# A change to a kernel

A Trainium2 kernel in Tile for eight cores. Each change is traced through the code before it is run; then its result is given, and at the end why.

## The kernel

This version passes the check below.

~~~python
import concourse.bass as bass
import concourse.tile as tile
from concourse import mybir
from concourse.libnrt import PhysicalAddress, get_dma_mask_from_physical, logical_to_physical_core_id
from concourse.masks import make_identity
BF = mybir.dt.bfloat16
F32 = mybir.dt.float32
F16 = mybir.dt.float16
ACT = mybir.ActivationFunctionType
ALU = mybir.AluOpType
AX = mybir.AxisListType
EPS = 1e-5
QD = 64
def input_shard_spec():
    return {
        "x": ("core_a", ("core_b", "hbm"), None),
        "ctx_4096": ("core_a", ("core_b", "hbm"), None),
        "L0_attn_Wq": (("core_b", "hbm"), None, None),
        "L0_ffn_expert_w": (("core_b", "hbm"), None),
    }
def chip(arm):
    rank = arm.logical % 8
    phys = [logical_to_physical_core_id(arm.logical - rank + r, arm.node_id_4, trn_type="TRN2") for r in range(8)]
    return rank, arm.pa.phys, phys
def send(cc, arm, dst, src, sem, done):
    rank, me, phys = chip(arm)
    mask = get_dma_mask_from_physical(me, me)
    dsts = [bass.Dst(dst, write_sem=sem.sem)]
    for r in (rank ^ 2, rank ^ 3, rank ^ 1):
        pa = PhysicalAddress.from_phys(phys[r])
        assert get_dma_mask_from_physical(me, phys[r]) == mask
        dsts.append(bass.Dst(dst, rid=pa.rid, pnc=pa.pnc, write_sem=sem.sem))
    cc.remote_dma_fused([bass.RemoteDMATransfer(dma_engine_mask=mask, srcs=[src], dsts=dsts)], local_sem=done)
    return bin(mask).count("1")
def kernel(tc: tile.TileContext, ins: dict, outs: list) -> None:
    nc = tc.nc
    pid = nc.partition_id()
    with (
        nc.allow_low_precision("bf16 activations"),
        tc.sbuf_pool(name="w", bufs=1) as wp,
        tc.sbuf_pool(name="p", bufs=2) as pp,
        tc.psum_pool(name="ps", bufs=1) as ps,
    ):
        gath = wp.tile([128, 8, 2, 512], BF, name="gath")
        wqs = [wp.tile([128, 8, QD], BF, name="wqs%d" % i) for i in range(4)]
        c16 = [wp.tile([128, 4, 1026], F16, name="c16_%d" % i) for i in range(2)]
        em = wp.tile([128, 4, 1024], BF, name="emall")
        order = (1, 2, 3, 4, 5, 6, 7)
        halves = {1: (12, 13), 2: (14, 17), 3: (2, 3), 4: (4, 7)}
        o_d = outs[0].rearrange("b s n -> (b s) n")
        with tc.collective(replica_groups=[list(range(8))], shared_outs=[gath[:]] + [t[:] for t in wqs + c16 + [em]], sems=18) as cc:
            with tc.manual_schedule():
                fin = body(tc, nc, cc, ins, wp, pp, ps, wqs, c16, em)
            for arm in tc.SwitchCoreId([mybir.EngineType.Pool], n=256):
                rank, me, phys = chip(arm)
                cc.wait_inc(cc.sems[9], 16, block_collective=True)
                def put(to, slot, src, sem):
                    pa = PhysicalAddress.from_phys(phys[to])
                    mask = get_dma_mask_from_physical(me, phys[to])
                    cc.remote_dma(slot, src, remote_sem=cc.sems[sem], pid=pa.pnc, routing_id=pa.rid, dma_engine_mask=mask)
                def got(frm, slot, sem):
                    n = bin(get_dma_mask_from_physical(phys[frm], me)).count("1")
                    cc.wait_inc(cc.sems[sem], n, acquire=[slot])
                whole = {5: 5, 6: 15, 7: 6}
                if rank == 0:
                    for r in order:
                        if r in halves:
                            for h in (1, 0):
                                got(r, gath[:, r, h, :], halves[r][1 - h])
                        else:
                            got(5 if r == 7 else r, gath[:, r, :, :], whole[r])
                elif rank in halves:
                    for h in (1, 0):
                        put(0, gath[:, rank, h, :], fin[:, h], halves[rank][1 - h])
                elif rank == 7:
                    put(5, gath[:, 7, :, :], fin, 6)
                else:
                    put(0, gath[:, rank, :, :], fin, whole[rank])
                    if rank == 5:
                        got(7, gath[:, 7, :, :], 6)
                        put(0, gath[:, 7, :, :], gath[:, 7, :, :], 6)
        o_h = o_d.rearrange("t (h n) -> t h n", h=2)
        with tc.If(pid == 0):
            for r, n, h in ((0, 1, 1), (0, 1, 0), (1, 1, 1), (1, 1, 0), (2, 2, 1), (4, 1, 1), (2, 1, 0), (4, 1, 0), (5, 1, None), (3, 1, 0), (6, 1, None), (7, 1, None)):
                to = o_h[128 * r:128 * r + 128 * n].rearrange("(r p) h n -> p r h n", p=128)
                src = gath[:, r:r + n] if r else fin.rearrange("p (r h) n -> p r h n", r=1)
                if h is not None:
                    to, src = to[:, :, h, :], src[:, :, h, :]
                nc.sync.dma_start(out=to, in_=src)
def body(tc, nc, cc, ins, wp, pp, ps, wqs, c16, em_all):
    pe, dve, act, pool, sp = nc.tensor, nc.vector, nc.scalar, nc.gpsimd, nc.sync
    def W(shape, dt, name):
        return wp.tile(shape, dt, name=name)
    def small(n, name, dt=F32):
        return wp.tile([128, n], dt, name=name)
    def bank(tag, shape=(128, 512), dt=F32, name=None):
        return ps.tile(list(shape), dt, name=name or "ps_" + tag, tag=tag, bufs={"A": 2, "S": 2, "M": 2}.get(tag, 1))
    xs = W([128, 1024], BF, "xs")
    wq = W([128, 2, 1024], BF, "wq")
    wq_mine = [W([128, 2, QD], BF, "wq_mine%d" % i) for i in range(4)]
    wk = W([128, 8, 256], BF, "wk")
    wv = W([128, 8, 256], BF, "wv")
    cx = W([128, 2, 1024], BF, "cx")
    cq = W([128, 2, 1026], F16, "cq")
    fc1 = W([128, 8, 512], BF, "fc1")
    gate = W([128, 8, 8], BF, "gate")
    up = W([128, 8, 2048], BF, "up")
    ew = W([128, 512], BF, "ew")
    down = W([128, 16, 1024], BF, "down")
    fc2 = W([128, 4, 1024], BF, "fc2")
    rows = W([128, 1536], BF, "rows")
    sc = W([128, 4], BF, "sc")
    warm = W([128, 128], BF, "warm")
    ident = W([128, 128], BF, "ident")
    make_identity(nc, ident[:])
    dve.memset(warm[:], 0.0)
    row0 = W([128, 128], BF, "row0")
    dve.memset(row0[:], 0.0)
    dve.memset(row0[0:1, :], 1.0)
    row4 = W([128, 128], BF, "row4")
    dve.memset(row4[:], 0.0)
    dve.memset(row4[0:4, :], 1.0)
    dve.memset(sc[:], 0.0)
    dve.memset(rows[:, 0:1536], 0.0)
    ident16 = W([128, 128], F16, "ident16")
    ones = W([128, 128], BF, "ones")
    pool.memset(ones[:], 1.0)
    eps = W([128, 1], F32, "eps")
    dve.memset(eps[:], EPS)
    dve.tensor_copy(ident16[:], ident[:])
    act.preload_act_table_set("natural_log_exp_and_others")
    for i, n in enumerate(("L0_xattn_x1_scale", "L0_xattn_x1_zp", "L0_xattn_x2_scale", "L0_xattn_x2_zp")):
        (act if i < 2 else pool).dma_start(out=sc[0:1, i:i + 1], in_=ins[n].rearrange("(o n) -> o n", o=1))
    def row(name, at, n):
        src = ins[name]
        src = src.rearrange("(o d) h -> o (d h)", o=1) if len(src.shape) == 2 else src.rearrange("(o n) -> o n", o=1)
        sp.dma_start(out=rows[0:1, at:at + n], in_=src)
    kt = lambda w: w.rearrange("(k p) n -> p k n", p=128)
    kv = lambda w: w.rearrange("(k p) d g -> p k (d g)", p=128)
    wq_f = wq[:].rearrange("p a n -> p (a n)")
    wqp = [wq_f[:, 2 * a:2 * b].rearrange("p (a n) -> p a n", a=2) for a, b in ((0, 512), (512, 768), (768, 1024))]
    w4 = [w.rearrange("p a (c r) -> p a c r", r=4) for w in wqp]
    def wq_load(i):
        a = (0, 512, 768)[i]
        sp.dma_start(out=wqp[i], in_=kv(ins["L0_attn_Wq"])[:, :, a:a + (512, 256, 256)[i]])
    wq_load(0)
    wq_load(1)
    sp.dma_start(out=xs[:], in_=ins["x"][0])
    def wk_load(lo, hi):
        sp.dma_start(out=wk[:, lo:hi, :], in_=kv(ins["L0_attn_Wk"])[:, lo:hi, :])
    wk_load(0, 4)
    wk_load(4, 6)
    row("L0_attn_bk", 1024, 256)
    bq_d = ins["L0_attn_bq"].rearrange("d h -> (d h)")
    sp.dma_start(out=rows[0:4, 0:1021], in_=bass.AP(tensor=bq_d.tensor, offset=bq_d.offset, ap=[[1, 4], [1, 1021]]))
    wk_load(6, 8)
    row("L0_attn_bv", 1280, 256)
    junk = bank("A", name="junk")
    for _ in range(20):
        pe.matmul(junk[:, 0:128], lhsT=warm[:], rhs=warm[:], start=True, stop=True)
    def wq_sum(i):
        n = 128 if i else 64
        t = bank("AS"[i < 2], (128, 128), name="wsum")
        for r in range(4):
            rhs = w4[i][:, :, :, r] if i else w4[i][:, 1, :, r]
            pe.matmul(t[:], lhsT=ident[:], rhs=rhs, start=(r == 0), stop=(r == 3))
        if i:
            act.copy(wq_mine[i + 1][:].rearrange("p a n -> p (a n)"), t[:])
        else:
            for j in range(2):
                act.copy(wq_mine[j][:, 1, :], t[:, QD * j:QD * j + QD])
                dve.tensor_reduce(wq_mine[j][:, 0, :], w4[0][:, 0, QD * j:QD * j + QD, :], axis=AX.X, op=ALU.add)
    wq_sem = (12, 13, 14, 17)
    def wq_send(parts, then=None):
        for arm in tc.SwitchCoreId([mybir.EngineType.Pool], n=256):
            rank = arm.logical % 8
            for i in parts:
                n = send(cc, arm, wqs[i][:, 2 * (rank % 4):2 * (rank % 4) + 2, :], wq_mine[i][:], cc.sems[wq_sem[i]], cc.sems[9])
                cc.wait_inc(cc.sems[9], n, acquire_for_writing=[wq_mine[i][:]])
            if then:
                then()
        for i in parts:
            cc.wait_inc(cc.sems[wq_sem[i]], 64, acquire=[wqs[i][:]])
    wq_sum(0)
    wq_sum(1)
    xr = small(256, "xr")
    xs4 = xs[:].rearrange("p (c r) -> p c r", r=4)
    wq_send((0,), lambda: pool.memset(wq_f[0:1, 1536:1537], 0.0))
    pool.tensor_tensor(out=xr[:, 128:256], in0=xs4[:, 128:256, 0], in1=xs4[:, 128:256, 1], op=ALU.add)
    wq_send((1, 2))
    wq_load(2)
    sp.dma_start(out=ew[:], in_=ins["L0_ffn_expert_w"][:, :])
    sp.dma_start(out=wv[:], in_=kv(ins["L0_attn_Wv"]))
    def filler(n, tile_):
        for _ in range(n):
            pe.matmul(tile_, lhsT=warm[:], rhs=warm[:], start=True, stop=True)
    filler(3, junk[:, 0:128])
    xT = W([128, 8, 128], BF, "t_x")
    for c, b in enumerate("TVMM"):
        tp = bank(b, (128, 2, 128), BF, "tp_x")
        for k in range(2):
            pe.transpose(tp[:, k, :], xs[:, 256 * c + 128 * k:256 * c + 128 * k + 128], ident[:])
        (act.copy if c % 2 else dve.tensor_copy)(xT[:, 2 * c:2 * c + 2, :], tp[:])
    dve.tensor_reduce(xr[:, 0:128], xs4[:, 0:128, :], axis=AX.X, op=ALU.add)
    for r in (2, 3):
        pool.tensor_tensor(out=xr[:, 128:256], in0=xr[:, 128:256], in1=xs4[:, 128:256, r], op=ALU.add)
    for i in range(2):
        sp.dma_start(out=cx[:, i, :], in_=kt(ins["ctx_4096"][0])[:, i, :])
    up_d = kt(ins["L0_ffn_up_w"])
    k_sb = W([128, 32, 8], BF, "k_sb")
    q_sb = W([128, 32, 8], BF, "q_sb")
    v_sb = W([128, 8, 32], BF, "v_sb")
    bq4 = rows[:, 0:1024].rearrange("p (c r) -> p r c", r=4)[:, 0, :]
    def bias(ts, b, start):
        for t, n, m in ts:
            pe.matmul(t[:], lhsT=row0[:], rhs=rows[:, b + n:b + m], start=start, stop=False)
    def kv_proj(ts, w, ks, start=True):
        for k in ks:
            for t, n, m in ts:
                pe.matmul(t[:], lhsT=xT[:, k, :], rhs=w[:, k, n:m], start=(start and k == 0), stop=(k == 7))
    def q_proj(tag, i):
        c = slice(QD * i, QD * i + QD)
        t = bank(tag, (128, QD), name="q_ps")
        pe.matmul(t[:], lhsT=row4[:], rhs=bq4[:, c], start=True, stop=False)
        for k in range(8):
            pe.matmul(t[:], lhsT=xT[:, k, :], rhs=wqs[i][:, k, :], start=False, stop=(k == 7))
        act.copy(q_sb[:].rearrange("p d g -> p (d g)")[:, c], t[:])
    kp = [(bank("A", (128, 160), name="k_ps"), 0, 160), (bank("T", (128, 96), name="k_ps"), 160, 256)]
    kv_proj(kp, wk, range(4))
    scp = bank("V", (128, 4), name="scp")
    pe.matmul(scp[:], lhsT=row0[:], rhs=sc[:], start=True, stop=True)
    scf = small(4, "scf")
    dve.tensor_copy(scf[:], scp[:])
    rs = small(4, "rs")
    dve.reciprocal(rs[:], scf[:])
    offs = small(4, "offs")
    dve.tensor_scalar(out=offs[:], in0=scf[:], scalar1=1024.0, scalar2=None, op0=ALU.add)
    kv_proj(kp, wk, (4, 5))
    bias(kp, 1024, False)
    kv_proj(kp, wk, (6, 7))
    for (t, n, m), copy in zip(kp, (dve.tensor_copy, act.copy)):
        copy(k_sb[:].rearrange("p e g -> p (e g)")[:, n:m], t[:])
    q_proj("A", 0)
    q_proj("S", 1)
    q_proj("S", 2)
    y1 = [bank("M", name="y1") for _ in range(2)]
    for h in range(2):
        pe.matmul(y1[h][:], lhsT=ident[:], rhs=xs[:, 512 * h:512 * h + 512], start=True, stop=True)
    wq_sum(2)
    vp = [(bank("A", (128, 256), name="v_ps"), 0, 256)]
    bias(vp, 1280, True)
    ewT = wq[:, 0, 0:512].rearrange("p (m k) -> p m k", m=4)
    ewp = bank("V", (128, 4, 128), BF, "ewp")
    for m in range(4):
        pe.transpose(ewp[:, m, :], ew[:, 128 * m:128 * m + 128], ident[:])
    act.copy(ewT, ewp[:])
    noff = small(1, "noff")
    act.activation(noff[:], offs[:, 1:2], ACT.Copy, scale=-1.0)
    noff2 = small(1, "noff2")
    act.activation(noff2[:], offs[:, 3:4], ACT.Copy, scale=-1.0)
    lnrs = small(1, "lnrs")
    act.activation(lnrs[:], rs[:, 0:1], ACT.Ln)
    s1 = small(5, "s1")
    s2 = small(5, "s2")
    DV = GV = 6
    p1s, ss, p2s, avs = {}, {}, {}, {}
    def P1(q, dv=DV):
        p1s[q] = p1 = pp.tile([128, 8, 32, 8], BF, name="p1", tag="p1", bufs=3)
        for eng, lo, hi in ((dve, 0, dv), (pool, dv, 8)):
            n = hi - lo
            eng.tensor_tensor(
                out=p1[:, lo:hi],
                in0=q_sb[:, 8 * q + lo:8 * q + hi, None, :].broadcast_to([128, n, 32, 8]),
                in1=k_sb[:, None, :, :].broadcast_to([128, n, 32, 8]),
                op=ALU.mult,
            )
    def S(q, mid=None):
        ss[q] = s = bank("S", (128, 8, 32), name="s")
        for g in range(8):
            if g == 4 and mid:
                mid()
            pe.matmul(s[:].rearrange("p d e -> p (d e)"), lhsT=ident[:], rhs=p1s[q][:, :, :, g].rearrange("p d e -> p (d e)"), start=(g == 0), stop=(g == 7))
    nms = {}
    def NM(q):
        nms[q] = nm = pp.tile([128, 8], BF, name="nm", tag="nm")
        dve.tensor_reduce(nm[:], ss[q][:], axis=AX.X, op=ALU.max, negate=True)
    def MX(q):
        s = ss[q]
        pe.matmul(s[:], lhsT=ident[:], rhs=nms[q][:, :, None].broadcast_to([128, 8, 32]), start=False, stop=True, skip_group_check=True)
    def EX(q):
        p2s[q] = p2 = pp.tile([128, 9, 8, 32], BF, name="p2", tag="p2", bufs=3)
        act.activation(p2[:, 8], ss[q][:], ACT.Exp, scale=float(1.0 / 32 ** 0.5))
    def P2(q, parts=1):
        p2 = p2s[q]
        w = 32 // parts
        for c in range(parts):
            es = slice(w * c, w * c + w)
            for eng, lo, hi in ((pool, GV, 8), (dve, 0, GV)):
                n = hi - lo
                eng.tensor_tensor(
                    out=p2[:, lo:hi, :, es],
                    in0=p2[:, 8:9, :, es].broadcast_to([128, n, 8, w]),
                    in1=v_sb[:, lo:hi, None, es].broadcast_to([128, n, 8, w]),
                    op=ALU.mult,
                )
    def AV(q, mid=None, at=12):
        avs[q] = av = bank("VT"[q % 2], (128, 8, 9), name="av")
        for e in range(32):
            if e == at and mid:
                mid()
            pe.matmul(av[:], lhsT=ident[:], rhs=p2s[q][:, :, :, e].rearrange("p g d -> p d g"), start=(e == 0), stop=(e == 31))
    ats = {}
    sa = small(4, "sa")
    def AT1(q):
        av = avs[q]
        rc = pp.tile([128, 8], F32, name="rc", tag="rc")
        dve.reciprocal(rc[:], av[:, :, 8])
        ats[q] = at = pp.tile([128, 8, 8], BF, name="at", tag="at")
        dve.scalar_tensor_tensor(
            out=at[:], in0=av[:, :, 0:8], scalar=1.0, in1=rc[:, :, None].broadcast_to([128, 8, 8]),
            op0=ALU.mult, op1=ALU.mult, accum_out=sa[:, q:q + 1],
        )
    def MO(q):
        at = ats[q]
        atf = at[:].rearrange("p d g -> p (d g)")
        wt = pp.tile([128, 64], F32, name="wt", tag="wt")
        dve.scalar_tensor_tensor(out=wt[:], in0=xr[:, 64 * q:64 * q + 64], scalar=0.5, in1=atf, op0=ALU.mult, op1=ALU.add)
        dve.scalar_tensor_tensor(out=s1[:, q + 1:q + 2], in0=sa[:, q:q + 1], scalar=4 / 1024.0, in1=s1[:, q:q + 1], op0=ALU.mult, op1=ALU.add)
        wj = pp.tile([128, 64], F32, name="wj", tag="wj")
        dve.tensor_tensor_reduce(
            out=wj[:], in0=atf, in1=wt[:], scale=4 / 1024.0, scalar=s2[:, q:q + 1],
            op0=ALU.mult, op1=ALU.add, accum_out=s2[:, q + 1:q + 2],
        )
    def AT2(q):
        at = ats[q]
        h, c = q // 2, 256 * (q % 2)
        pe.matmul(
            y1[h][:, c:c + 256], lhsT=ident[:],
            rhs=at[:].rearrange("p d g -> p (d g)")[:, :, None].broadcast_to([128, 64, 4]),
            start=False, stop=True, skip_group_check=True,
        )
    csum = small(2, "csum")
    def CC(k):
        dve.tensor_scalar(out=cx[:, k, :], in0=cx[:, k, :], scalar1=lo[:], scalar2=hi[:], op0=ALU.max, op1=ALU.min)
    def CA(k):
        act.activation(cq[:, k, 0:1024], cx[:, k, :], ACT.Identity, bias=offs[:, 3:4], scale=rs[:, 2:3], accum_out=csum[:, k:k + 1])
        act.activation(cq[:, k, 1024:1025], csum[:, k:k + 1], ACT.Identity, bias=noff2[:], scale=1.0 / 1024)
    def CS(k, then):
        for arm in tc.SwitchCoreId([mybir.EngineType.Pool], n=256):
            n = send(cc, arm, c16[k][:, arm.logical % 4, :], cq[:, k, :], cc.sems[10 + k], cc.sems[9])
            then()
            cc.wait_inc(cc.sems[9], n, acquire_for_writing=[cq[:, k, :]])
        cc.wait_inc(cc.sems[10 + k], 64, acquire=[c16[k][:]])
    def mx(q):
        if q not in nms:
            NM(q)
        MX(q)
        EX(q)
    P1(0, 7)
    wq_send((3,), lambda: pool.memset(fc2[0:1, 0, 0:1], 0.0))
    sp.dma_start(out=fc2[:], in_=kt(ins["L0_ffn_fc2_w"]))
    bet = W([128, 1024], BF, "bet")
    sp.dma_start(out=bet[:], in_=ins["L0_ffn_ln_beta"][:].partition_broadcast(128))
    P1(1)
    lo = small(1, "lo")
    dve.scalar_tensor_tensor(out=lo[:], in0=scf[:, 3:4], scalar=-1.0, in1=scf[:, 2:3], op0=ALU.mult, op1=ALU.mult)
    S(0)
    P1(2)
    hi = small(1, "hi")
    dve.scalar_tensor_tensor(out=hi[:], in0=scf[:, 2:3], scalar=255.0, in1=lo[:], op0=ALU.mult, op1=ALU.add)
    kv_proj(vp, wv, range(8), False)
    act.copy(v_sb[:], vp[0][0][:].rearrange("p (e g) -> p g e", g=8))
    mx(0)
    q_proj("A", 3)
    CC(0)
    CC(1)
    dve.memset(cq[:, :, 1025:1026], 1.0)
    S(1)
    P2(0)
    CA(0)
    CS(0, lambda: pool.memset(fc1[0:1, 0, 0:1], 0.0))
    sp.dma_start(out=fc1[:], in_=kt(ins["L0_ffn_fc1_w"]))
    sp.dma_start(out=gate[:], in_=kt(ins["L0_ffn_gate_w"]))
    def mid():
        mx(1)
    S(2, mid=mid)
    P1(3)
    NM(2)
    AV(0)
    P2(1)
    CA(1)
    mx(2)
    sq = wk[:, 0:4, :].rearrange("p a b -> p (a b)")
    act.activation(sq[:, 0:256], xr[:], ACT.Copy, scale=1 / 1024.0, accum_out=s1[:, 0:1])
    sx = small(1, "sx")
    act.activation(sq, xs[:], ACT.Square, scale=1 / 32.0, accum_out=sx[:])
    act.activation(s2[:, 0:1], sx[:], ACT.Identity, bias=eps[:])
    AT1(0)
    S(3)
    CS(1, lambda: pool.memset(up[0:1, 0, 0:1], 0.0))
    for c in range(4):
        sp.dma_start(out=up[:, :, 512 * c:512 * c + 512], in_=up_d[:, :, 512 * c:512 * c + 512])
    gam = W([128, 1024], BF, "gam")
    sp.dma_start(out=gam[:], in_=ins["L0_ffn_ln_gamma"][:].partition_broadcast(128))
    P2(2)
    AV(1, mid=lambda: mx(3), at=26)
    AT2(0)
    s12 = small(1, "s12")
    dve.tensor_tensor(out=s12[:], in0=scf[:, 0:1], in1=scf[:, 2:3], op=ALU.mult)
    ns12 = small(1, "ns12")
    dve.tensor_scalar(out=ns12[:], in0=s12[:], scalar1=-1.0, scalar2=None, op0=ALU.mult)
    MO(0)
    ns12z = small(1, "ns12z")
    dve.tensor_tensor(out=ns12z[:], in0=ns12[:], in1=offs[:, 3:4], op=ALU.mult)
    AT1(1)
    P2(3, 2)
    AV(2, mid=lambda: AT2(1), at=20)
    y01 = W([128, 512], F32, "y01")
    act.copy(y01[:], y1[0][:])
    AT1(2)
    MO(1)
    MO(2)
    AV(3, mid=lambda: AT2(2), at=26)
    AT1(3)
    MO(3)
    emp = [bank("A", name="emp") for _ in range(2)]
    def em_mm(h, ms):
        for m in ms:
            pe.matmul(emp[h][:], lhsT=ewT[:, m, :], rhs=fc2[:, m, 512 * h:512 * h + 512], start=(m == 0), stop=(m == 3))
    em_mm(0, range(3))
    AT2(3)
    em_mm(0, (3,))
    em_mm(1, range(4))
    junk = bank("V", name="junk2")
    filler(6, junk[:, 0:128])
    def ln_rstd(var, bias, name):
        l = small(1, name + "_l")
        act.activation(l[:], var, ACT.Ln, bias=bias)
        r = small(1, name + "_r")
        act.activation(r[:], l[:], ACT.Exp, scale=-0.5)
        return r
    mean1 = s1[:, 4:5]
    mm = small(1, "mm")
    act.activation(mm[:], sa[:, 3:4], ACT.Square, bias=s1[:, 3:4], scale=4 / 1024.0)
    l1 = small(1, "l1")
    act.activation(l1[:], mm[:], ACT.Ln, bias=s2[:, 4:5], scale=-1.0)
    qa = small(1, "qa")
    act.activation(qa[:], l1[:], ACT.Exp, scale=-0.5, bias=lnrs[:])
    qb = small(1, "qb")
    dve.scalar_tensor_tensor(out=qb[:], in0=mean1, scalar=qa[:], in1=offs[:, 1:2], op0=ALU.mult, op1=ALU.subtract, reverse1=True)
    q1 = W([128, 1024], F16, "q1")
    def qclamp(cs):
        z = q1[:, cs]
        dve.tensor_scalar(out=z, in0=z, scalar1=1024.0, scalar2=1279.0, op0=ALU.max, op1=ALU.min)
    qt = [slice(256 * c, 256 * c + 256) for c in range(4)]
    q1T = W([128, 8, 128], F16, "q1T")
    qtp = [bank(t, (128, 2, 128), F16, "tp_q1") for t in "SVST"]
    def qtr(c):
        for j in range(2):
            pe.transpose(qtp[c][:, j, :], q1[:, 256 * c + 128 * j:256 * c + 128 * j + 128], ident16[:])
    def qevac(c):
        to, frm = q1T[:, 2 * c:2 * c + 2, :], qtp[c][:]
        if c % 2:
            dve.tensor_scalar(out=to, in0=frm, scalar1=offs[:, 1:2], scalar2=None, op0=ALU.subtract)
        else:
            act.activation(to, frm, ACT.Identity, bias=noff[:])
    for c in (2, 3):
        act.activation(q1[:, qt[c]], y1[1][:, 256 * c - 512:256 * c - 256], ACT.Identity, bias=qb[:], scale=qa[:])
    for c, eng in ((0, dve), (1, pool)):
        eng.tensor_scalar(out=q1[:, qt[c]], in0=y01[:, qt[c]], scalar1=qa[:], scalar2=qb[:], op0=ALU.mult, op1=ALU.add)
    for c in range(4):
        qclamp(qt[c])
        qtr(c)
    for c in range(4):
        qevac(c)
    em_mine = wq[:, 1, :]
    for h in range(2):
        act.copy(em_mine[:, 512 * h:512 * h + 512], emp[h][:])
    for arm in tc.SwitchCoreId([mybir.EngineType.Pool], n=256):
        send(cc, arm, em_all[:, arm.logical % 4, :], em_mine, cc.sems[16], cc.sems[9])
        pool.memset(down[0:1, 0, 0:1], 0.0)
        pool.memset(down[0:1, 0, 512:513], 0.0)
    cc.wait_inc(cc.sems[16], 64, acquire=[em_all[:]])
    dn_d = kt(ins["L0_ffn_down_w"])
    for c in range(2):
        sp.dma_start(out=down[:, 8 * c:8 * c + 8, 0:512], in_=dn_d[:, 8 * c:8 * c + 8, 0:512])
    for n in (512, 768):
        sp.dma_start(out=down[:, :, n:n + 256], in_=dn_d[:, :, n:n + 256])
    x1n = fc2[:, 2, :]
    xa = small(1, "xa")
    dve.tensor_tensor(out=xa[:], in0=qa[:], in1=scf[:, 0:1], op=ALU.mult)
    xo = small(1, "xo")
    dve.tensor_scalar(out=xo[:], in0=mean1, scalar1=xa[:], scalar2=-1.0, op0=ALU.mult, op1=ALU.mult)
    o = [bank("S", name="o0"), bank("S", (128, 256), name="o1"), bank("A", (128, 256), name="o2")]
    ocols = [slice(0, 512), slice(512, 768), slice(768, 1024)]
    x2 = wk[:, 0:4, :].rearrange("p a b -> p (a b)")
    x2T = W([128, 8, 128], BF, "x2T")
    def xmm(i, ks):
        for k in ks:
            pe.matmul(o[i][:], lhsT=q1T[:, k, :], rhs=c16[k % 2][:, k // 2, ocols[i]], start=(k == 0), stop=(k == 7))
    def xout(i):
        dve.scalar_tensor_tensor(out=x2[:, ocols[i]], in0=o[i][:], scalar=s12[:], in1=x1n[:, ocols[i]], op0=ALU.mult, op1=ALU.add)
    om = bank("V", (128, 2), name="om")
    tps = [bank(t, (128, 4, 128), BF, "tp_x2") for t in "TV"]
    def tpx(ks):
        for k in ks:
            pe.transpose(tps[k // 4][:, k % 4, :], x2[:, 128 * k:128 * k + 128], ident[:])
    def tevac(eng, a, b):
        t = tps[a // 4][:, a % 4:a % 4 + b - a, :]
        (act.copy if eng is act else dve.tensor_copy)(x2T[:, a:b, :], t)
    xmm(0, range(2))
    for k in range(8):
        pe.matmul(om[:], lhsT=q1T[:, k, :], rhs=c16[k % 2][:, k // 2, 1024:1026], start=(k == 0), stop=(k == 7))
    xmm(0, range(2, 8))
    xmm(1, range(8))
    xp = small(1, "xp")
    dve.tensor_scalar(out=xp[:], in0=om[:, 0:1], scalar1=ns12[:], scalar2=xo[:], op0=ALU.mult, op1=ALU.add)
    xq = small(1, "xq")
    dve.scalar_tensor_tensor(out=xq[:], in0=om[:, 1:2], scalar=ns12z[:], in1=xp[:], op0=ALU.mult, op1=ALU.add)
    act.activation(x1n[:, 0:512], y1[0][:], ACT.Identity, bias=xq[:], scale=xa[:])
    dve.tensor_scalar(out=x1n[:, 512:1024], in0=y1[1][:], scalar1=xa[:], scalar2=xq[:], op0=ALU.mult, op1=ALU.add)
    st2 = W([128, 2, 6], F32, "st2")
    lat = bank("A", (128, 4, 128), name="lat")
    def fc1_mm(ks):
        for m in range(4):
            for k in ks:
                pe.matmul(
                    lat[:, m, :], lhsT=fc1[:, k, 128 * m:128 * m + 128], rhs=x2T[:, k, :],
                    start=(m == 0 and k == 0), stop=(k == 7), skip_group_check=True,
                )
    xout(0)
    tpx(range(4))
    tevac(act, 0, 4)
    xmm(2, range(8))
    xout(1)
    tpx((4, 5))
    tevac(act, 4, 6)
    fc1_mm(range(4))
    xout(2)
    tpx((6, 7))
    tevac(dve, 6, 8)
    fc1_mm((4, 5))
    fc1_mm((6, 7))
    for h in range(2):
        dve.bn_stats(st2[:, h, :], x2[:, 512 * h:512 * h + 512])
    mv2 = small(2, "mv2")
    dve.bn_aggr(mv2[:], st2[:].rearrange("p a b -> p (a b)"))
    ve2 = small(1, "ve2")
    dve.tensor_scalar(out=ve2[:], in0=mv2[:, 1:2], scalar1=EPS, scalar2=None, op0=ALU.add)
    eps3 = small(1, "eps3")
    dve.tensor_scalar(out=eps3[:], in0=ve2[:], scalar1=ve2[:], scalar2=EPS, op0=ALU.mult, op1=ALU.mult)
    lg = bank("T", (128, 8), name="lg")
    for k in range(8):
        pe.matmul(lg[:], lhsT=x2T[:, k, :], rhs=gate[:, k, :], start=(k == 0), stop=(k == 7))
    rstd2 = ln_rstd(ve2[:], 0.0, "ln2")
    top = small(8, "top")
    dve.max(top[:], lg[:])
    rw = small(1, "rw")
    dve.tensor_tensor(out=rw[:], in0=top[:, 0:1], in1=top[:, 1:2], op=ALU.add)
    drw = W([128, 128], BF, "drw")
    dve.tensor_scalar(out=drw[:], in0=ident[:], scalar1=rw[:], scalar2=None, op0=ALU.mult)
    hT = fc2[:, 0:2, :].rearrange("p a (b n) -> p (a b) n", n=128)
    def up_chunk(c):
        hp = bank("S", (128, 4, 128), name="hp")
        for j in range(4):
            m = 4 * c + j
            for k in range(8):
                pe.matmul(hp[:, j, :], lhsT=up[:, k, 128 * m:128 * m + 128], rhs=x2T[:, k, :], start=(k == 0), stop=(k == 7))
        rT = pp.tile([128, 4, 128], BF, name="rT", tag="rT")
        act.activation(rT[:], hp[:], ACT.Relu)
        dve.tensor_tensor(out=hT[:, 4 * c:4 * c + 4, :], in0=rT[:], in1=rT[:], op=ALU.mult)
    up_chunk(0)
    rwb = bank("A", (128, 128), name="rwb")
    pe.matmul(rwb[:], lhsT=ones[:], rhs=drw[:], start=True, stop=True)
    rwb_sb = W([128, 128], F32, "rwb_sb")
    act.copy(rwb_sb[:], rwb[:])
    eT = W([128, 4, 128], BF, "eT")
    dve.tensor_tensor(out=eT[:], in0=lat[:], in1=rwb_sb[:, None, :].broadcast_to([128, 4, 128]), op=ALU.mult)
    xb = wk[:, 4:8, :].rearrange("p a b -> p (a b)")
    act.activation(xb, x2, ACT.Copy, scale=rstd2[:])
    up_chunk(1)
    pool.tensor_tensor(out=xb, in0=xb, in1=bet[:], op=ALU.add)
    up_chunk(2)
    up_chunk(3)
    nident = W([128, 128], BF, "nident")
    dve.tensor_scalar(out=nident[:], in0=ident[:], scalar1=-1.0, scalar2=None, op0=ALU.mult)
    fg = wv[:, 0:4, :].rearrange("p a b -> p (a b)")
    djunk = xT[:].rearrange("p a b -> p (a b)")
    ajunk = xs
    cols = [slice(0, 512), slice(512, 768), slice(768, 896), slice(896, 1024)]
    last, head = cols[3], slice(0, 896)
    N = 1024.0
    def dots(out, a, b, scale, init=0.0, junk=None):
        dve.tensor_tensor_reduce(out=junk, in0=a, in1=b, scale=scale, scalar=init, op0=ALU.mult, op1=ALU.add, accum_out=out)
    stx = W([128, 2, 6], F32, "stx")
    for h in range(2):
        dve.bn_stats(stx[:, h, :], xb[:, 512 * h:512 * h + 512])
    mvx = small(2, "mvx")
    dve.bn_aggr(mvx[:], stx[:].rearrange("p a b -> p (a b)"))
    vxe = small(1, "vxe")
    dve.tensor_scalar(out=vxe[:], in0=mvx[:, 1:2], scalar1=EPS, scalar2=None, op0=ALU.add)
    xc = x2
    dve.tensor_scalar(out=xc, in0=xb, scalar1=mvx[:, 0:1], scalar2=None, op0=ALU.subtract)
    su = W([128, 3, 3], F32, "su")
    uu = small(3, "uu")
    sg = small(2, "sg")
    gg = small(1, "gg")
    act.activation(ajunk[:, head], gam[:, head], ACT.Copy, scale=-1.0, accum_out=sg[:, 0:1])
    act.activation(ajunk[:, head], gam[:, head], ACT.Square, scale=1 / 32.0, accum_out=gg[:])
    dots(sg[:, 1:2], xc[:, head], gam[:, head], -2 / N, junk=djunk[:, head])
    f = [bank("M", name="f0"), bank("M", (128, 256), name="f1"), bank("A", (128, 128), name="f2"), bank("T", (128, 128), name="f3")]
    st3 = W([128, 4, 6], F32, "st3")
    for i in range(4):
        c = cols[i]
        for m in range(16):
            pe.matmul(f[i][:], lhsT=hT[:, m, :], rhs=down[:, m, c], start=(m == 0), stop=False)
        for k in range(4):
            pe.matmul(f[i][:], lhsT=eT[:, k, :], rhs=em_all[:, k, c], start=False, stop=(k == 3))
        if i < 3:
            before = lambda j: su[:, i - 1, j:j + 1] if i else 0.0
            dots(su[:, i, 0:1], f[i][:], gam[:, c], 1.0, before(0), fg[:, c])
            dve.bn_stats(st3[:, i, :], f[i][:])
            act.activation(ajunk[:, c], fg[:, c], ACT.Square, scale=1 / 32.0, accum_out=uu[:, i:i + 1])
            dots(su[:, i, 1:2], fg[:, c], xc[:, c], 2 / N, before(1), djunk[:, c])
            n = c.stop - c.start
            at = (c.start + 512) % 1024
            dots(su[:, i, 2:3], fg[:, c], gam[:, c], -2 / N, before(2), djunk[:, at:at + n])
    uu3 = small(1, "uu3")
    dve.tensor_reduce(uu3[:], uu[:], axis=AX.X, op=ALU.add)
    dve.bn_stats(st3[:, 3, :], f[3][:])
    mv3 = small(2, "mv3")
    dve.bn_aggr(mv3[:], st3[:].rearrange("p a b -> p (a b)"))
    m3 = mv3[:, 0:1]
    ycols = [slice(512, 896), last, slice(0, 304), slice(304, 512)]
    y3 = [bank(b, (128, c.stop - c.start), name="y3") for b, c in zip("SVSM", ycols)]
    for i in (0, 2, 3):
        pe.matmul(y3[i][:], lhsT=ident[:], rhs=fg[:, ycols[i]], start=True, stop=False)
    l3 = small(1, "l3")
    act.activation(l3[:], mv3[:, 1:2], ACT.Ln, bias=eps3[:])
    dm = W([128, 128], BF, "dm")
    pool.tensor_scalar(out=dm[:], in0=ident[:], scalar1=m3, scalar2=-1.0, op0=ALU.mult, op1=ALU.mult)
    for i in (0, 2, 3):
        pe.matmul(y3[i][:], lhsT=dm[:], rhs=gam[:, ycols[i]], start=False, stop=False)
    se = small(1, "se")
    dve.scalar_tensor_tensor(out=fg[:, last], in0=f[3][:], scalar=m3, in1=gam[:, last], op0=ALU.subtract, op1=ALU.mult, accum_out=se[:])
    s3 = W([128, 1], BF, "s3")
    act.activation(s3[:], l3[:], ACT.Exp, scale=0.5)
    s3f = small(1, "s3f")
    act.copy(s3f[:], s3[:])
    ee1 = small(1, "ee1")
    act.activation(ajunk[:, last], fg[:, last], ACT.Square, scale=1 / 32.0, accum_out=ee1[:])
    n = small(2, "n")
    dve.scalar_tensor_tensor(out=n[:], in0=sg[:], scalar=m3, in1=su[:, 2, 0:2], op0=ALU.mult, op1=ALU.add)
    t = small(1, "t")
    pool.tensor_scalar(out=t[:], in0=gg[:], scalar1=m3, scalar2=su[:, 2, 2:3], op0=ALU.mult, op1=ALU.add)
    ee0 = small(1, "ee0")
    pool.tensor_scalar(out=ee0[:], in0=t[:], scalar1=m3, scalar2=uu3[:], op0=ALU.mult, op1=ALU.add)
    pe.matmul(y3[1][:], lhsT=ident[:], rhs=fg[:, last], start=True, stop=False)
    m4 = small(1, "m4")
    dve.tensor_scalar(out=m4[:], in0=n[:, 0:1], scalar1=se[:], scalar2=1 / N, op0=ALU.add, op1=ALU.mult)
    xe = small(1, "xe")
    dots(xe[:], fg[:, last], xc[:, last], 2 / N, n[:, 1:2], djunk[:, 0:128])
    w = small(1, "w")
    dve.scalar_tensor_tensor(out=w[:], in0=m4[:], scalar=m4[:], in1=ee1[:], op0=ALU.mult, op1=ALU.subtract, reverse1=True)
    xi = small(1, "xi")
    dve.scalar_tensor_tensor(out=xi[:], in0=s3[:], scalar=vxe[:], in1=xe[:], op0=ALU.mult, op1=ALU.add)
    ve = small(1, "ve")
    dve.tensor_tensor(out=ve[:], in0=ee0[:], in1=w[:], op=ALU.add)
    m4n = small(1, "m4n")
    dve.tensor_scalar(out=m4n[:], in0=m4[:], scalar1=-1.0, scalar2=None, op0=ALU.mult)
    dr = W([128, 128], BF, "dr")
    dve.tensor_scalar(out=dr[:], in0=ident[:], scalar1=s3[:], scalar2=None, op0=ALU.mult)
    for i in range(4):
        pe.matmul(y3[i][:], lhsT=dr[:], rhs=xc[:, ycols[i]], start=False, stop=True)
    l4 = small(1, "l4")
    act.activation(l4[:], xi[:], ACT.Ln, bias=ve[:], scale=s3f[:])
    rstd4 = small(1, "rstd4")
    act.activation(rstd4[:], l4[:], ACT.Exp, scale=-0.5)
    nmr4 = small(1, "nmr4")
    act.activation(nmr4[:], m4n[:], ACT.Copy, scale=rstd4[:])
    fin = W([128, 1024], BF, "fin")
    for i in range(4):
        c = ycols[i]
        if i in (0, 3):
            dve.tensor_scalar(out=fin[:, c], in0=y3[i][:], scalar1=m4[:], scalar2=rstd4[:], op0=ALU.subtract, op1=ALU.mult)
        else:
            act.activation(fin[:, c], y3[i][:], ACT.Identity, bias=nmr4[:], scale=rstd4[:])
    return fin[:].rearrange("p (h n) -> p h n", h=2)
~~~

## The check

Each version is built for the chip and then run in the instruction-level simulator with its race detector on. The run must end, and the outputs must be finite and agree with the reference within bounds. A version can fail by a data race, a semaphore race, a deadlock, NaN or inf, wrong values, a read of memory that it has not written, or a refusal by the build. The simulator fills memory that was never written with NaN and refuses most reads of bytes that still belong to an earlier tile. Tile gives a tile its slot at its first write; tiles of one tag take their slots in the order in which the code first writes them, while other ready work may be reordered; a deadlock over slots is found when the kernel is built. The race detector takes semaphore waits and drains, with what follows from them, as order. Queue order serves between TensorE's matmuls and transposes, except in the row-tile case below; on another engine it does not order a compute instruction's write after an earlier compute instruction's read, whatever the distance. It also counts as data races, when nothing orders them, two engines on one PSUM bank and 32-partition quadrant, reads included; two matmuls from different row tiles of one tiling mode into one bank and quadrant; and two Pool instructions in which different Q7 cores both read or both write the same 16 partitions, the cores being counted from each operand's start partition. A wait on an engine's compute instruction covers its earlier compute instructions. Most reads of SBUF or PSUM bytes last written under another tensor's name are refused, padding included.

## Change 1, to the kernel above

~~~diff
--- before.py
+++ after.py
@@ -46,7 +46,7 @@
         c16 = [wp.tile([128, 4, 1026], F16, name="c16_%d" % i) for i in range(2)]
         em = wp.tile([128, 4, 1024], BF, name="emall")
         order = (1, 2, 3, 4, 5, 6, 7)
-        halves = {1: (12, 13), 2: (14, 17), 3: (2, 3), 4: (4, 7)}
+        halves = {1: (12, 13), 2: (14, 17), 3: (10, 11), 4: (4, 7)}
         o_d = outs[0].rearrange("b s n -> (b s) n")
         with tc.collective(replica_groups=[list(range(8))], shared_outs=[gath[:]] + [t[:] for t in wqs + c16 + [em]], sems=18) as cc:
             with tc.manual_schedule():
@@ -204,8 +204,7 @@
     dve.tensor_reduce(xr[:, 0:128], xs4[:, 0:128, :], axis=AX.X, op=ALU.add)
     for r in (2, 3):
         pool.tensor_tensor(out=xr[:, 128:256], in0=xr[:, 128:256], in1=xs4[:, 128:256, r], op=ALU.add)
-    for i in range(2):
-        sp.dma_start(out=cx[:, i, :], in_=kt(ins["ctx_4096"][0])[:, i, :])
+    sp.dma_start(out=cx[:], in_=kt(ins["ctx_4096"][0]))
     up_d = kt(ins["L0_ffn_up_w"])
     k_sb = W([128, 32, 8], BF, "k_sb")
     q_sb = W([128, 32, 8], BF, "q_sb")
~~~

### Trace

1. Hunk 1 changes `halves[3]` from `(2, 3)` to `(10, 11)`: rank 3's final put of its two half rows into rank 0's `gath[:, 3, h, :]`, and rank 0's matching `got`, now use semaphores 10 and 11. Hunk 2 replaces two SP loads of `cx[:, i, :]` by one load of `cx[:]`, shape [128, 2, 1024] bf16. No PSUM bank, pool tag or tile size changes.

2. Sender and receiver must agree. Rank 3 runs `for h in (1, 0): put(0, gath[:, rank, h, :], fin[:, h], halves[rank][1 - h])`: h=1 gives index 0, semaphore 10; h=0 gives index 1, semaphore 11. Rank 0 runs `got(r, gath[:, r, h, :], halves[r][1 - h])`: the same 10 and 11. Both counts come from the mask for the route from rank 3 to rank 0. Indices 10 and 11 lie below `sems=18`.

3. Who else uses 10 and 11? `CS(k)` sends `cq[:, k, :]` with `cc.sems[10 + k]` and then does `cc.wait_inc(cc.sems[10 + k], 64, acquire=[c16[k][:]])`. On rank 0 the senders are ranks 0, 2, 3 and 1 (XOR with 2, 3, 1), each giving a quarter of the 64. So rank 3 increments rank 0's semaphore 10 twice: once for `c16[0]`, once at the end. `wq_sem = (12, 13, 14, 17)` and 16 for `em` do not overlap.

4. Can rank 3's final increment reach rank 0 before rank 0's `CS(0)` wait for 64 is met, so that it stands in for a missing c16 part? Rank 3's put is placed after `body`, behind `cc.wait_inc(cc.sems[16], 64, acquire=[em_all[:]])` on rank 3, and `fin` is computed from matmuls over `em_all`. That 64 needs the sends of all four ranks of the group, rank 0's among them.

5. Does rank 0's `em` send come after its own waits on 10 and 11? In `body` the order is `CS(0, ...)`, `CS(1, ...)`, and far later `send(cc, arm, em_all[:, arm.logical % 4, :], em_mine, cc.sems[16], ...)`. The sends sit in Pool arms and the schedule is manual. The data gives no shorter path, since `em_mine` comes from `ewT` and `fc2` alone, so the order rests on Pool's stream: the waits stand ahead of the `em` send there. A met wait on the same sequencer holds back the later issue. The chain closes: rank 0 waits 10 and 11, sends em; rank 3 waits 16, forms `fin`, puts. The old increments are fully consumed before the new ones can start.

6. What if a rank outside the group had been given 10 and 11? Rank 4's chain runs through group 4 to 7 and would not include rank 0's em send. But the hunk moves rank 3, which is in group 0 to 3, and rank 4 keeps `(4, 7)`, unused elsewhere. On ranks other than 0, semaphores 10 and 11 receive no new put.

7. Is rank 0's `got(3, ..., 10)` able to be met by c16 increments? The earlier `wait_inc` accounts for all 64, one quarter per sender. After it only rank 3's half-1 put increments 10, and only its half-0 put increments 11. The two halves have separate semaphores, so one cannot satisfy the other's wait.

8. Semaphores 2 and 3 now have no sender and no waiter; their only uses were the two lines of step 2. No wait is left without an increment.

9. Hunk 2: does `kt(ins["ctx_4096"][0])` have exactly two k blocks? The shard's full shape is not printed. The use fixes it: `xmm` contracts 8 blocks of 128 as `c16[k % 2][:, k // 2, ...]`, 4 ranks times 2 blocks, which is 1024 rows, matching `q1`'s 1024 columns. With four shards along `("core_b", "hbm")`, each holds 256 rows and k=2. Shapes agree at [128, 2, 1024].

10. Is the merged access legal? Destination dim 0 is 128 partitions and later dims stay in the row; the source's last dim is contiguous. It is the form of the `fc1` and `gate` loads. Per the Trainium skill, 128 partitions spread over 16 engines, with far fewer than 65,535 descriptors each.

11. Who reads `cx`? `CC(0)` and `CC(1)` clamp it in place on VectorE, then `CA(k)` reads it. Both now depend on one DMA that writes all 4096 bytes per partition. `CC(0)` only waits longer, and `cx` has no earlier owner. The DMA depends on no later instruction, so no cycle arises.

12. The forecast is a pass. The riskiest point is the second use of semaphores 10 and 11 on rank 0; rank 3's `cc.wait_inc(cc.sems[16], 64, ...)`, which needs rank 0's later em send, orders it. The remaining doubt is how the builder counts a reused semaphore.

Verdict before the run: it passes the check (chance of passing: 91 in 100).

### Result

The version failed with a semaphore race.

~~~text
concourse.bass_interp.WorkerRaceCondition: Worker process crashed during simulation: 1 (exit code 1)
Worker 1 raised bass_rust.SemaphoreRace: core 3 (I-6061) increments semaphore 111:collective_10_88 from 64 to 80 and is ordered neither after PE's earlier waits for it nor after every update those waits counted: on hardware it may be what one of them saw instead.
~~~

## Why change 1 failed

Another version passed the same check. Against the failing version:

~~~diff
--- before.py
+++ after.py
@@ -46,7 +46,7 @@
         c16 = [wp.tile([128, 4, 1026], F16, name="c16_%d" % i) for i in range(2)]
         em = wp.tile([128, 4, 1024], BF, name="emall")
         order = (1, 2, 3, 4, 5, 6, 7)
-        halves = {1: (12, 13), 2: (14, 17), 3: (10, 11), 4: (4, 7)}
+        halves = {1: (12, 13), 2: (14, 17), 3: (2, 3), 4: (4, 7)}
         o_d = outs[0].rearrange("b s n -> (b s) n")
         with tc.collective(replica_groups=[list(range(8))], shared_outs=[gath[:]] + [t[:] for t in wqs + c16 + [em]], sems=18) as cc:
             with tc.manual_schedule():
~~~

Changing `halves` to `3: (10, 11)` gives rank 3's final puts the semaphores that `CS(k)` announces with `cc.wait_inc(cc.sems[10 + k], 64, acquire=[c16[k][:]])`. Without `block_collective=True`, that call only declares a count, and the wait falls to the later reader of `c16`. That reader is PE in `xmm` and the `om` matmuls, hence "PE's earlier waits".

Rank 0's em send needs only `em_mine`, which comes from `em_mm`, and PE runs `em_mm` before `xmm(0, range(2))`. Rank 3's `fin` needs rank 0's em send, so its chain proves nothing about rank 0's later PE wait. The em counts also do not show the checker that ranks 0, 1 and 2 have landed their `c16` increments on rank 0. The increment from 64 to 80 is therefore unordered on both counts. The message states the rule.

The repair's `3: (2, 3)` uses two semaphores that nothing else uses, so it removes the sharing.

The Trainium skill's DMA page says a semaphore increment lands after every earlier write of its SDMA engine, across queues. Every `send` uses the mask `(me, me)`, so each peer's em increment likely follows its `c16` increments; no chip run shows this for remote writes. If it holds there, every counted `c16` update has landed on rank 0 before rank 3's put, and the fault is a missing proof rather than a wrong value.

On a chip. Only the checker objects to this; by the code and the pages no harm to the result on a chip follows (not run).

The trace in hindsight. Step 5 went wrong: "A met wait on the same sequencer holds back the later issue." It assumed that `CS`'s `wait_inc` runs on Pool. By default it executes nothing. The code hints at this: only `cc.wait_inc(cc.sems[9], 16, block_collective=True)` asks to block, while the others name buffers in `acquire=` or `acquire_for_writing=`. Following `c16` to its reader leads to `xmm` on PE, printed after `em_mm` and after the em send.

The reused 12, 13, 14 and 17 would have shown the contrast. Their waits belong to `q_proj`, which precedes `em_mm` on PE, so rank 0's em send does follow them.

Step 7's "After it" and step 12's claim that rank 3's wait on semaphore 16 "orders it" inherit the error. Step 4 rightly found that rank 3 needs rank 0's em send, but nothing places that send after the wait in question. Step 3's arithmetic agrees with the message: four senders of 16 make 64, and the put makes 80.

To carry over. When a change reuses a collective semaphore, find each engine that waits for its count, those that later touch the `acquire=` buffer among them, since a plain `cc.wait_inc` itself executes nothing. Then check that the new increment's chain starts after each such engine's wait, or else after every update that the wait counts; the message reports an increment that has neither order.
